# A change to a kernel

A Trainium2 kernel in raw Bass. Each change is traced through the code before it is run; then its result is given, and at the end why.

## The inputs

The reference program's inputs, by name, type and shape:

~~~text
x: float32 [2, 512, 128]
ctx_1024: float32 [2, 32, 128]
mask_BxSxS2_bf0: bool [2, 512, 32]
mask_BxS2_bf0: bool [2, 32]
mask_Bx1xSxS2_if1: int32 [2, 1, 512, 32]
L0_attn_qkv_w: float32 [384, 128]
L0_attn_qkv_b: float32 [384]
L0_attn_proj_w: float32 [128, 128]
L0_attn_proj_b: float32 [128]
L0_xattn_Wq: float32 [128, 128]
L0_xattn_bq: float32 [128]
L0_xattn_Wk: float32 [128, 128]
L0_xattn_bk: float32 [128]
L0_xattn_Wv: float32 [128, 128]
L0_xattn_bv: float32 [128]
L0_xattn_Wo: float32 [128, 128]
L0_xattn_bo: float32 [128]
L0_ffn_w1: float32 [512, 128]
L0_ffn_b1: float32 [512]
L0_ffn_w2: float32 [128, 512]
L0_ffn_b2: float32 [128]
L1_attn_Wq: float32 [128, 128]
L1_attn_Wk: float32 [128, 128]
L1_attn_Wv: float32 [128, 128]
L1_attn_Wo: float32 [128, 128]
L1_attn_bo: float32 [128]
L1_xattn_Wv: float32 [128, 128]
L1_xattn_Wk: float32 [128, 128]
L1_xattn_Wq: float32 [128, 128]
L1_xattn_Wo: float32 [128, 128]
L1_xattn_bo: float32 [128]
L1_ffn_W1: float32 [512, 128]
L1_ffn_b1: float32 [512]
L1_ffn_W2: float32 [128, 512]
L1_ffn_b2: float32 [128]
~~~

## The kernel

This version passes the check below. Parts that the changes do not touch are left out, as marked.

~~~python
from contextlib import ExitStack
import numpy as np
import concourse.bass as bass
from concourse import mybir
from concourse.alu_op_type import AluOpType as ALU
F32 = mybir.dt.float32
BF16 = mybir.dt.bfloat16
U8 = mybir.dt.uint8
I32 = mybir.dt.int32
ACT = mybir.ActivationFunctionType
AX = mybir.AxisListType
RMAX = bass.bass_isa.ReduceOp.max
RADD = bass.bass_isa.ReduceOp.add
B, S, D, H, S2, F = 2, 512, 128, 16, 32, 512
HD = D // H
P = 128
NT = B * S // P
TB = S // P
T = B * S
FC = F // P
SCALE = 1.0 / float(np.sqrt(HD))
ATTN = {0: 0, 1: 1, 3: 2, 4: 3}
TILED = {0: 0, 1: 1, 4: 2}
OUT_W = {0: "proj", 1: "xo0", 3: "ao", 4: "xo1"}
LAG = 4
ROUND = 1.5 * 2.0 ** 23
NEG = -1e30
W_AT = {}
# ... lines 29 to 33 left out
W_COLS = _c
C_AT = {"bq": 0, "bk": 1, "xbq": 2, "xbk": 3, "b1": 4}
C_COLS = 4 + FC
R_AT = {}
# ... lines 38 to 41 left out
R_COLS = _c
K_AT = {}
# ... lines 44 to 48 left out
K_COLS = _c
K_FIRST = K_AT["causal"][0]
QKV_W = 3 * D
def constants():
    k = np.zeros((P, K_COLS), np.float32)
    p = np.arange(P)
    def put(name, a):
        k[:, K_AT[name][0]:K_AT[name][1]] = a.reshape(P, -1)
    put("ident", np.eye(P))
    put("headblk", (p[:, None] // HD == p[None, :] // HD))
    put("head16", (p[:, None] // HD == np.arange(H)[None, :]))
    put("pairmask", (p[:, None] // HD % 2 == np.arange(2)[None, :])
        & ((p[:, None] < 16 * PRODUCTS) | ((p[:, None] // 16 == PRODUCTS) & (p[:, None] % HD < 3))))
    put("causal", np.where(p[None, :] > p[:, None], NEG, 0.0))
    put("causalT", np.where(p[:, None] > p[None, :], NEG, 0.0))
    hk = np.arange(H * S2)
    put("blkK", (p[:, None] // HD == hk[None, :] // S2))
    v = np.zeros((P, 4, D + H))
    for j in range(4):
        v[:, j, :D] = (p[None, :] // HD == 4 * j + p[:, None] // S2)
        v[:, j, D:] = (np.arange(H)[None, :] == 4 * j + p[:, None] // S2)
    put("blkV", v)
    put("rep", np.where(p[:, None] < S2, p[:, None] == hk[None, :] % S2, 0.0))
    return k
PRODUCTS = 6
STACKS = ((0, 3, 0, 0), (3, 2, 0, 1), (5, 1, 0, 2))
PAIRS = H // 2
ROWS1 = 16 * PRODUCTS
ROWS2 = ROWS1 + 16
COL1 = {3: 0, 2: 512, 0: 896, 1: 1024}
COL2 = {0: 0, 1: 512, 3: 896, 2: 1024}
HEADW = 1280
NH = B * H
QUAD = 4
EW = 32
LEAD = 6
def build(nc, x, xT, wT, cols, rows, consts, ctxT, w1, w2, g1, g2, m0, m1, out):
    ctx = ExitStack()
    with ctx:
        def sb(name, shape, dt=F32):
            return ctx.enter_context(nc.sbuf_tensor(name, shape, dt))
        names = {}
        def sem(name):
            if name not in names:
                names[name] = ctx.enter_context(nc.semaphore(name))
            return names[name]
        ps = ctx.enter_context(nc.psum_tensor("ps", [P, 8, 512], F32))
        bounce = nc.dram_tensor("bounce", (2, B, P, 3, S), BF16, kind="Internal").ap()
        def bank(n):
            return ps[:, n, :]
        W = sb("W", [P, W_COLS])
        C = sb("C", [P, C_COLS])
        R = sb("R", [P, R_COLS])
        K = sb("K", [P, K_COLS])
        XTQ = sb("XTQ", [P, 3 * T])
        XT = [XTQ[:, i * T:(i + 1) * T] for i in range(2)]
        QT = XTQ[:, 2 * T:3 * T]
        PE_ = XTQ[:, 0:2 * HEADW].rearrange("p (a n) -> p a n", a=2)
        X = [sb(f"X{i}", [P, NT, D]) for i in range(2)]
        XB = sb("XB", [P, NT, D])
        RES = sb("RES", [P, NT, D])
# ... lines 110 to 117 left out
        ATT = sb("ATT", [P, NT, D])
        ATTT = sb("ATTT", [P, T])
# ... lines 120 to 124 left out
        HH = sb("HH", [P, FC * T])
        QKV = HH[:, 0:NT * 3 * D].rearrange("p (t c) -> p t c", t=NT)
        KS = HH[:, :].bitcast(BF16).rearrange("p (h n) -> p h n", h=PAIRS)
        scratch = sb("scratch", [P, 3 * T])
        KT, QE, KE = (scratch[:, i * T:(i + 1) * T] for i in range(3))
        SS = scratch[:, 0:T].rearrange("p (a h k) -> p a h k", a=2, h=H)
        PP = scratch[:, T:2 * T].rearrange("p (a n) -> p a n", a=2)
        PT = scratch[:, 2 * T:3 * T].rearrange("p (a n) -> p a n", a=2)
        parts = scratch[:, :].bitcast(BF16).rearrange("p (a c n) -> p a c n", a=2, c=3)
        QC, KC = parts[:, 0], parts[:, 1]
        KUall = [sb(f"KU{u}", [P, PAIRS * T], BF16) for u in range(2)]
        KU = [a[:, :].rearrange("p (h n) -> p h n", h=PAIRS) for a in KUall]
        HQ = KUall[0][:, 0:FC * T]
        XQ = KUall[0][:, 4 * T:5 * T]
        XQT = KUall[0][:, 5 * T:6 * T]
        xqf = KUall[0][:, 6 * T:8 * T].bitcast(F32)
        WNAMES = ("w1n", "w2n", "g1n", "g2n")
        WN = {n: KUall[1][:, 2 * F * i:2 * F * (i + 1)].bitcast(F32) for i, n in enumerate(WNAMES)}
        WQ = {n: KUall[1][:, F * (8 + i):F * (9 + i)] for i, n in enumerate(WNAMES)}
# ... lines 144 to 157 left out
        CT = sb("CT", [P, B * S2])
        CR = sb("CR", [P, B, 4, S2])
        xk = sb("xk", [P, 2, B * S2])
        KB = sb("KB", [P, 2, B, H, S2])
        VB = sb("VB", [P, 2, B, 4, D + H])
# ... lines 163 to 169 left out
        MB = sb("MB", [S2, 2, T], BF16)
# ... lines 171 to 173 left out
        VA = sb("VA", [P, NT, H, EW])
        QS = sb("QS", [P, PAIRS, T], BF16)
        negm = sb("negm", [P, NT, H])
        nrest = sb("nrest", [P, TB, QUAD])
        NS = sb("NS", [P, NT, H, HD], BF16)
        OT = sb("OT", [P, S])
        rz = sb("rz", [P, 2, TB, QUAD])
        WQT = {n: sb(n + "t", [P, F], BF16) for n in WN}
# ... lines 182 to 186 left out
        fs = sb("fs", [P, 16])
        fall = sb("fall", [P, 2])
        HQT = sb("HQT", [P, 2, F], BF16)
# ... lines 190 to 197 left out
        def w(name):
            return W[:, W_AT[name][0]:W_AT[name][1]]
        def row(name):
            return R[:, R_AT[name][0]:R_AT[name][1]]
        def k(name):
            return K[:, K_AT[name][0]:K_AT[name][1]]
        def tile(t, n=P):
            return slice(t * n, (t + 1) * n)
        def batch(b):
            return slice(b * TB, (b + 1) * TB)
        def heads(a):
            return a.unsqueeze(2).to_broadcast([P, a.shape[1], HD])
        def split(a, n):
            return a.rearrange("p (a b) -> p a b", b=n)
        block = ctx.enter_context(nc.Block())
        @block.sync
        def _(sp):
            sp.dma_start(XT[0][:, :], xT).then_inc(sem("xT_loaded"), 16)
            sp.dma_start(w("qkv"), wT[:, 0:QKV_W]).then_inc(sem("qkv_loaded"), 16)
            sp.dma_start(C[:, :], cols).then_inc(sem("cols_loaded"), 16)
            sp.dma_start(row("qkv_b"), rows[0:QKV_W].partition_broadcast(P)).then_inc(sem("qkvb_loaded"), 16)
            sp.dma_start(K[:, 0:K_FIRST], consts[:, 0:K_FIRST]).then_inc(sem("consts0_loaded"), 16)
            sp.dma_start(X[0][:, :, :], x.rearrange("b (t p) d -> p (b t) d", p=P)).then_inc(sem("x_loaded"), 16)
            sp.dma_start(W[:, QKV_W:W_COLS], wT[:, QKV_W:W_COLS]).then_inc(sem("w_loaded"), 16)
            sp.dma_start(CT[:, :], ctxT).then_inc(sem("ctx_loaded"), 16)
            sp.dma_start(R[:, QKV_W:R_COLS], rows[QKV_W:R_COLS].partition_broadcast(P)).then_inc(sem("rows_loaded"), 16)
            sp.dma_start(K[:, K_FIRST:K_COLS], consts[:, K_FIRST:K_COLS]).then_inc(sem("consts_loaded"), 16)
            sp.dma_start(mwords[:, :], m0).then_inc(sem("m0_loaded"), 16)
            sp.dma_start(mraw1[:, :], m1).then_inc(sem("m1_loaded"), 16)
            for n, a in (("w1n", w1), ("w2n", w2), ("g1n", g1), ("g2n", g2)):
                src = a.rearrange("(j p) d -> p j d", p=P) if a.shape[0] == F else a
                dst = split(WN[n][:, :], D) if a.shape[0] == F else WN[n][:, :]
                sp.dma_start(dst, src).then_inc(sem(n + "_loaded"), 16)
            sp.wait_ge(sem("ks_ones"), 1)
            for b in range(B):
                sl = slice(b * S, (b + 1) * S)
                for n, (name, src, dst) in enumerate((("q", QC, QS), ("k", KC, KS))):
                    sp.wait_ge(sem(f"{name}_split"), b + 1)
                    sp.dma_start(bounce[n, b, :, :, :], src[:, :, sl]).then_inc(sem(f"{name}_out{b}"), 16)
                for n, (name, src, dst) in enumerate((("q", QC, QS), ("k", KC, KS))):
                    sp.wait_ge(sem(f"{name}_out{b}"), 16)
                    stored = bounce[n, b, :, :, :].rearrange("(h r) c n -> c r h n", r=16)
                    for at, count, part_q, part_k in STACKS:
                        for i in range(count):
                            part = part_q + i if n == 0 else part_k
                            sp.dma_start(dst[16 * (at + i):16 * (at + i) + 16, :, sl], stored[part, :, :, :]
                                         ).then_inc(sem(f"{name}_stacked{b}"), 16)
            for b in range(B):
                sp.wait_ge(sem(f"ln_applied{b}"), 6)
                sp.dma_start(out[b].rearrange("(t p) d -> p t d", p=P), X[0][:, b * TB:(b + 1) * TB, :]
                             ).then_inc(sem("stored"), 16)
            sp.wait_ge(sem("stored"), 16 * B)
        @block.gpsimd
        def _(pool):
            chain = [0]
            def step(ins):
                chain[0] += 1
                ins.then_inc(sem("pool_step"), 1)
                pool.wait_ge(sem("pool_step"), chain[0])
            nc.gpsimd.memset(half[:, :], -0.5).then_inc(sem("half_set"), 1)
            nc.gpsimd.memset(ones[:, :], 1.0).then_inc(sem("ones_set"), 1)
            nc.gpsimd.memset(NS[:, :, :, :], 0.0).then_inc(sem("ns_cleared"), 1)
            nc.gpsimd.memset(eps1[:, :], 1e-6).then_inc(sem("eps_set"), 1)
            step(nc.gpsimd.memset(VA[:, :, :, :], 0.0))
            nc.gpsimd.memset(VA[:, :, :, HD:HD + 1], 1.0).then_inc(sem("va_ones"), 1)
            pool.wait_ge(sem("consts0_loaded"), 16)
            nc.gpsimd.tensor_copy(identB[:, :], k("ident")).then_inc(sem("identB_ready"), 1)
            pool.wait_ge(sem("ctx_loaded"), 16)
            for b in range(B):
                last = nc.gpsimd.tensor_copy(CR[:, b, :, :], CT[:, tile(b, S2)].unsqueeze(1).to_broadcast([P, 4, S2]))
            last.then_inc(sem("ctxrep_ready"), 1)
            pool.wait_ge(sem("consts_loaded"), 16)
            nc.gpsimd.tensor_copy(causalB[:, :], k("causal"))
            nc.gpsimd.tensor_copy(causalTB[:, :], k("causalT")).then_inc(sem("causal_ready"), 1)
            nc.gpsimd.tensor_copy(repB[:, :], k("rep")[0:S2, :]).then_inc(sem("rep_ready"), 1)
            pool.wait_ge(sem("rows_loaded"), 16)
            pool.wait_ge(sem("x_loaded"), 16)
            nc.gpsimd.tensor_tensor(XB[:, :, :], X[0][:, :, :], row("res0").unsqueeze(1).to_broadcast([P, NT, D]),
                                    ALU.add).then_inc(sem("xb_ready"), B)
            pool.wait_ge(sem("m0_loaded"), 16)
            pool.wait_ge(sem("m1_loaded"), 16)
            step(nc.gpsimd.tensor_copy(padf[:, :], mpad[:, :]))
            for b in range(B):
                sl = slice(b * S, (b + 1) * S)
                step(nc.gpsimd.tensor_scalar(mf[:, sl], mraw0[:, sl], padf[:, b:b + 1], NEG, ALU.add, ALU.mult))
            step(nc.gpsimd.tensor_copy(MB[:, 0, :], mf[:, :]))
            step(nc.gpsimd.tensor_scalar(mf[:, :], mraw1[:, :], 0.0, -1e20, ALU.is_equal, ALU.mult))
            nc.gpsimd.tensor_copy(MB[:, 1, :], mf[:, :]).then_inc(sem("masks_ready"), 1)
            def ln_pool(l):
                for b in range(B):
                    pool.wait_ge(sem("ln_var"), B * l + b + 1)
                    sl = batch(b)
                    power = nc.gpsimd.tensor_tensor(rstd[:, sl], varp[:, sl], half[:, sl], ALU.pow)
                    if b == 0:
                        step(power)
                        power = nc.gpsimd.tensor_tensor(nbias[:, sl], nmean[:, sl], rstd[:, sl], ALU.mult)
                    power.then_inc(sem("ln_rstd"), 1)
                if l in (0, 2, 3, 4):
                    for b in range(B):
                        pool.wait_ge(sem(f"ln_applied{b}"), l + 1)
                        nc.gpsimd.tensor_tensor(XB[:, batch(b), :], X[(l + 1) % 2][:, batch(b), :],
                                                row(f"res{l + 1}").unsqueeze(1).to_broadcast([P, TB, D]),
                                                ALU.add).then_inc(sem("xb_ready"), 1)
            def integers(n, g, scales, ternary):
                for j in range(scales):
                    sl = slice(j * F // scales, (j + 1) * F // scales)
                    last = nc.gpsimd.tensor_scalar(wtmp[:, sl], WN[g][:, sl], winv[:, n + j:n + j + 1], ROUND, ALU.mult, ALU.add)
                step(last)
                if ternary:
                    step(nc.gpsimd.tensor_scalar(wtmp[:, :], wtmp[:, :], ROUND + 1.0, ROUND - 1.0, ALU.min, ALU.max))
                nc.gpsimd.tensor_scalar(WQ[g][:, :], wtmp[:, :], ROUND, None, ALU.subtract).then_inc(sem(g + "_quantised"), 1)
                pool.wait_ge(sem(g + "_quantised"), 1)
            for n in range(2):
                pool.wait_ge(sem("gabs_ready"), n + 1)
                nc.gpsimd.partition_all_reduce(gall[:, n:n + 1], gsum[:, n:n + 1], P, RADD).then_inc(sem("gall_ready"), 1)
            pool.wait_ge(sem("half_set"), 1)
            for n, g, scales in ((0, "w1n", FC), (FC, "w2n", 1)):
                pool.wait_ge(sem(g + "_scaled"), 1)
                integers(n, g, scales, False)
            ln_pool(0)
            pool.wait_ge(sem("g1n_scaled"), 1)
            integers(5, "g1n", 1, True)
            pool.wait_ge(sem("g2n_scaled"), 1)
            integers(6, "g2n", 1, True)
            ln_pool(1)
            pool.wait_ge(sem("xmax_ready"), 1)
            nc.gpsimd.partition_all_reduce(fall[:, 0:1], fs[:, 0:1], P, RMAX).then_inc(sem("xall_ready"), 1)
            pool.wait_ge(sem("hmax_ready"), 1)
            nc.gpsimd.partition_all_reduce(fall[:, 1:2], fs[:, 1:2], P, RMAX).then_inc(sem("hall_ready"), 1)
            pool.wait_ge(sem("hq_ready"), FC)
            nc.gpsimd.memset(KS[ROWS1:P, :, :], 1.0).then_inc(sem("ks_ones"), 1)
            pool.wait_ge(sem("ks_ones"), 1)
            for l in range(2, 6):
                ln_pool(l)
        @block.scalar
        def _(act):
            def ln_apply(l):
                act.wait_ge(sem("ln_rstd"), B * l + 1)
                for t in range(TB):
                    last = nc.scalar.activation(X[(l + 1) % 2][:, t, :], RES[:, t, :], ACT.Identity,
                                                bias=nbias[:, t:t + 1], scale=rstd[:, t:t + 1])
                last.then_inc(sem("ln_applied0"), 1)
            def weights_copy(first):
                for n in (first, first + 1):
                    act.wait_ge(sem("wT_psum"), n + 1)
                    nc.scalar.copy(WQT[WNAMES[n]][:, :], bank(n).bitcast(BF16)[:, 0:F]).then_inc(sem("wT_ready"), 1)
            def xt_copy(l, b):
                act.wait_ge(sem("xT_psum"), B * (l - 1) + b + 1)
                nc.scalar.copy(XT[l % 2][:, b * S:(b + 1) * S], bank(4 + b)).then_inc(sem("xT_ready"), 1)
            def att_copy(l, b):
                act.wait_ge(sem("attT_psum"), B * ATTN[l] + b + 1)
                nc.scalar.copy(ATTT[:, b * S:(b + 1) * S], bank(4 + b)).then_inc(sem("attT_ready"), 1)
            def cross(l, n):
                for b in range(B):
                    xt_copy(l, b)
                    act.wait_ge(sem("xq_psum"), B * n + b + 1)
                    nc.scalar.activation(QT[:, b * S:(b + 1) * S], bank(4 + b), ACT.Identity,
                                         bias=C[:, 2:3] if n == 0 else 0.0).then_inc(sem("xq_ready"), 1)
                for t in range(NT):
                    act.wait_ge(sem("xs_shifted"), NT * n + t + 1)
# ... lines 358 to 382 left out
            for n in range(2):
                act.wait_ge(sem("xk_psum"), 2)
                nc.scalar.activation(xk[:, n, :], ps[:, 7, n * 64:n * 64 + 64], ACT.Identity,
                                     bias=C[:, 3:4] if n == 0 else 0.0).then_inc(sem("xk_ready"), 1)
            act.wait_ge(sem("eps_set"), 1)
            for b in range(B):
# ... lines 389 to 457 left out
        def _(dve):
            chain = [0]
            def step(ins):
                chain[0] += 1
                ins.then_inc(sem("dve_step"), 1)
                dve.wait_ge(sem("dve_step"), chain[0])
            def layer_norm(l, residual):
                for b in range(B):
                    residual(b)
                    for t in range(b * TB, (b + 1) * TB):
                        last = nc.vector.bn_stats(stats[:, t, :], RES[:, t, :])
                    step(last)
                    for t in range(b * TB, (b + 1) * TB):
                        last = nc.vector.bn_aggr(mv[:, t, :], stats[:, t, :])
                    step(last)
                    sl = batch(b)
                    if b == 0:
                        nc.vector.tensor_scalar(nmean[:, sl], mv[:, sl, 0], -1.0, None, ALU.mult)
                    nc.vector.tensor_scalar(varp[:, sl], mv[:, sl, 1], 1e-5, None, ALU.add).then_inc(sem("ln_var"), 1)
                dve.wait_ge(sem("ln_rstd"), B * l + 2)
                for t in range(TB, NT):
                    last = nc.vector.tensor_scalar(X[(l + 1) % 2][:, t, :], RES[:, t, :], mv[:, t, 0:1], rstd[:, t:t + 1],
                                                   ALU.subtract, ALU.mult)
                last.then_inc(sem("ln_applied1"), 1)
            def attn_residual(l, order):
                def residual(b):
                    dve.wait_ge(sem("y_psum"), B * l + b + 1)
                    dve.wait_ge(sem("xb_ready"), B * order + b + 1)
                    step(nc.vector.tensor_tensor(RES[:, batch(b), :], split(bank(4 + b), D), XB[:, batch(b), :], ALU.add))
                return residual
            def cross(l, n):
                for t in range(NT + 3):
                    if t < NT:
# ... lines 491 to 495 left out
                        nc.vector.tensor_tensor(SS[:, t % 2, :, :], s3, xmax[:, t, :].unsqueeze(2).to_broadcast([P, H, S2]),
                                                ALU.subtract).then_inc(sem("xs_shifted"), 1)
                    if t >= 3:
                        u = t - 3
# ... lines 500 to 505 left out
                        nc.vector.tensor_tensor(split(ATT[:, u, :], HD), split(o[:, 0:D], HD), heads(xz[:, u % 2, :]),
                                                ALU.mult).then_inc(sem("att_ready"), 1)
            def int8_scales(n, by_chunk, at):
                dve.wait_ge(sem(n + "_loaded"), 16)
                c = FC if by_chunk else 1
                step(nc.vector.tensor_reduce(wam[:, at:at + c], split(WN[n][:, :], F // c), AX.X, ALU.max,
                                             apply_absolute_value=True))
                step(nc.vector.tensor_scalar(ws[:, at:at + c], wam[:, at:at + c], 1e-8, 1.0 / 127.0, ALU.max, ALU.mult))
                nc.vector.reciprocal(winv[:, at:at + c], ws[:, at:at + c]).then_inc(sem(n + "_scaled"), 1)
            def ternary_sums():
                for n, g in enumerate(("g1n", "g2n")):
                    dve.wait_ge(sem(g + "_loaded"), 16)
                    nc.vector.tensor_reduce(gsum[:, n:n + 1], WN[g][:, :], AX.X, ALU.add, apply_absolute_value=True
                                            ).then_inc(sem("gabs_ready"), 1)
            def ternary_scales():
                for n, g in enumerate(("g1n", "g2n")):
                    dve.wait_ge(sem("gall_ready"), n + 1)
                    step(nc.vector.tensor_scalar(ws[:, 5 + n:6 + n], gall[:, n:n + 1], 1.0 / (F * D), 1e-5, ALU.mult, ALU.max))
                    nc.vector.reciprocal(winv[:, 5 + n:6 + n], ws[:, 5 + n:6 + n]).then_inc(sem(g + "_scaled"), 1)
            def block_keys():
                dve.wait_ge(sem("consts_loaded"), 16)
                for n in range(2):
                    dve.wait_ge(sem("xk_ready"), n + 1)
                    for b in range(B):
                        last = nc.vector.tensor_tensor(KB[:, n, b, :, :], split(k("blkK"), S2),
                                                       xk[:, n, tile(b, S2)].unsqueeze(1).to_broadcast([P, H, S2]), ALU.mult)
                    last.then_inc(sem("kb_ready"), 1)
# ... lines 533 to 546 left out
            for t in range(NT):
                dve.wait_ge(sem("qkv_psum"), t + 1)
                nc.vector.tensor_tensor(QKV[:, t, :], ps[:, 4 + t % 4, 0:3 * D], row("qkv_b"), ALU.add).then_inc(sem("qkv_biased"), 1)
            dve.wait_ge(sem("consts0_loaded"), 16)
            for b in range(B):
# ... lines 552 to 557 left out
                nc.vector.scalar_tensor_tensor(wden[:, b, :, :], k("head16").unsqueeze(1).to_broadcast([P, 2, H]), 1e-6,
                                               wden[:, b, :, :], ALU.mult, ALU.add).then_inc(sem("wden_ready"), 1)
            for b in range(B):
                dve.wait_ge(sem("den_psum"), b + 1)
# ... lines 562 to 577 left out
            for b in range(B):
                dve.wait_ge(sem("con_psum"), b + 1)
                step(nc.vector.tensor_scalar(alloc_in[:, b, :], ps[:, 2 + b, 0:TB * H], 1e-6, 1.0, ALU.add, ALU.min))
                nc.vector.tensor_scalar(alloc_in[:, b, :], alloc_in[:, b, :], -1.0, None, ALU.max).then_inc(sem("con_clipped"), 1)
            for b in range(B):
                dve.wait_ge(sem("comp_ready"), b + 1)
# ... lines 584 to 599 left out
            for b in range(B):
                dve.wait_ge(sem("fo_psum"), b + 1)
                nc.vector.tensor_tensor(ATT[:, b * TB:(b + 1) * TB, :].rearrange("p t (h d) -> p (t h) d", d=HD),
                                        split(bank(b), HD), heads(fa[:, b, :]), ALU.mult).then_inc(sem("att_ready"), TB)
            ternary_scales()
            layer_norm(0, attn_residual(0, 0))
# ... lines 606 to 609 left out
            step(nc.vector.tensor_reduce(fs[:, 0:1], X[0][:, :, :], AX.XY, ALU.max))
            nc.vector.tensor_copy(fs[:, 2:3], fs[:, 0:1]).then_inc(sem("xmax_ready"), 1)
            dve.wait_ge(sem("xall_ready"), 1)
            step(nc.vector.tensor_scalar(fs[:, 4:5], fall[:, 0:1], 1e-8, 1.0 / 255.0, ALU.max, ALU.mult))
            step(nc.vector.reciprocal(fs[:, 5:6], fs[:, 4:5]))
            dve.wait_ge(sem("xT_ready"), B * 1 + 2)
            step(nc.vector.tensor_scalar(xqf[:, :], XT[0][:, :], fs[:, 5:6], 0.0, ALU.mult, ALU.max))
            nc.vector.tensor_scalar(XQT[:, :], xqf[:, :], ROUND, ROUND, ALU.add, ALU.subtract).then_inc(sem("xint_ready"), 1)
            step(nc.vector.tensor_scalar(sc1[:, :], ws[:, 0:FC], fs[:, 4:5], None, ALU.mult))
            step(nc.vector.reciprocal(isc1[:, :], sc1[:, :]))
            step(nc.vector.tensor_tensor(bq1[:, :], C[:, 4:4 + FC], isc1[:, :], ALU.mult))
            step(nc.vector.tensor_scalar(bq1[:, :], bq1[:, :], ROUND, ROUND, ALU.add, ALU.subtract))
            nc.vector.tensor_tensor(bq1[:, :], bq1[:, :], sc1[:, :], ALU.mult).then_inc(sem("f1_scales"), 1)
            for n in range(FC * B):
                j, b = n // B, n % B
                dve.wait_ge(sem("fh_ready"), n + 1)
                last = nc.vector.tensor_reduce(hmax[:, n:n + 1], HH[:, j * T + b * S:j * T + (b + 1) * S], AX.X, ALU.max)
            step(last)
            step(nc.vector.tensor_reduce(fs[:, 1:2], hmax[:, :], AX.X, ALU.max))
            nc.vector.tensor_copy(fs[:, 3:4], fs[:, 1:2]).then_inc(sem("hmax_ready"), 1)
            dve.wait_ge(sem("hall_ready"), 1)
            step(nc.vector.tensor_scalar(fs[:, 6:7], fall[:, 1:2], 1e-8, 1.0 / 255.0, ALU.max, ALU.mult))
            step(nc.vector.reciprocal(fs[:, 7:8], fs[:, 6:7]))
            for j in range(FC):
                sl = slice(j * T, (j + 1) * T)
                step(nc.vector.tensor_scalar(HH[:, sl], HH[:, sl], fs[:, 7:8], ROUND, ALU.mult, ALU.add))
                nc.vector.tensor_scalar(HQ[:, sl], HH[:, sl], ROUND, 255.0, ALU.subtract, ALU.min).then_inc(sem("hq_ready"), 1)
            dve.wait_ge(sem("srow_psum"), 1)
            step(nc.vector.tensor_scalar(srow[:, :], ps[:, 4, 0:D], fs[:, 6:7], None, ALU.mult))
            step(nc.vector.reciprocal(irow[:, :], srow[:, :]))
            step(nc.vector.tensor_tensor(brow[:, :], row("res2"), irow[:, :], ALU.mult))
            step(nc.vector.tensor_scalar(brow[:, :], brow[:, :], ROUND, ROUND, ALU.add, ALU.subtract))
            step(nc.vector.tensor_tensor(brow[:, :], brow[:, :], srow[:, :], ALU.mult))
            step(nc.vector.tensor_tensor(XB[:, :, :], X[0][:, :, :], brow[:, :].unsqueeze(1).to_broadcast([P, NT, D]), ALU.add))
            def ffn_residual(b):
                dve.wait_ge(sem("y_psum"), B * 2 + b + 1)
                step(nc.vector.tensor_tensor(RES[:, batch(b), :], split(bank(6 + b), D),
                                             srow[:, :].unsqueeze(1).to_broadcast([P, TB, D]), ALU.mult))
                step(nc.vector.tensor_tensor(RES[:, batch(b), :], RES[:, batch(b), :], XB[:, batch(b), :], ALU.add))
            layer_norm(2, ffn_residual)
            for b in range(B):
                sl = slice(b * S, (b + 1) * S)
                for n, (name, C3) in enumerate((("q", QC), ("k", KC))):
                    dve.wait_ge(sem(f"{name}_high"), b + 1)
                    if b:
                        dve.wait_ge(sem(f"{name}_split"), b)
                    else:
                        dve.wait_ge(sem("ln_applied1"), 3)
                    nc.vector.tensor_tensor(rest[:, n, :], bank(2 * n + b), C3[:, 0, sl], ALU.subtract
                                            ).then_inc(sem(f"{name}_rest"), 1)
                for n, (name, C3) in enumerate((("q", QC), ("k", KC))):
                    dve.wait_ge(sem(f"{name}_middle"), b + 1)
                    dve.wait_ge(sem(f"{name}_rest"), b + 1)
                    nc.vector.tensor_tensor(C3[:, 2, sl], rest[:, n, :], C3[:, 1, sl], ALU.subtract
                                            ).then_inc(sem(f"{name}_split"), 1)
            for b in range(B):
                dve.wait_ge(sem("av_psum"), b + 1)
                nc.vector.tensor_copy(VA[:, b * TB:(b + 1) * TB, :, 0:HD].rearrange("p t h d -> p (t h) d"),
                                      split(bank(6 + b), HD)).then_inc(sem("va_ready"), 1)
            def mask_keys(b):
                sl = slice(b * S, (b + 1) * S)
                dve.wait_ge(sem(f"k_stacked{b}"), 16 * PRODUCTS)
                if b == 0:
                    dve.wait_ge(sem("ks_ones"), 1)
                for u in range(2):
                    nc.vector.tensor_scalar(KU[u][:, :, sl], KS[:, :, sl], k("pairmask")[:, u:u + 1], None, ALU.mult
                                            ).then_inc(sem("ku_ready"), 1)
            def head_maxima(n):
                b, h = n // H, n % H
                dve.wait_ge(sem("s_psum"), n + 1)
                at = 3 * (n % 2) if n < LEAD else 0
                flat = ps[:, at:at + 3, :].rearrange("p a b -> p (a b)")
                for i in range(TB):
                    last = nc.vector.tensor_reduce(negm[:, b * TB + i, h:h + 1], flat[:, COL1[i]:COL1[i] + P * (i + 1)],
                                                   AX.X, ALU.max, negate=True)
                last.then_inc(sem("max_ready"), 1)
            def split_maxima(g):
                dve.wait_ge(sem("max_ready"), QUAD * (g + 1))
                b, h = g * QUAD // H, g * QUAD % H
                m = negm[:, b * TB:(b + 1) * TB, h:h + QUAD]
                high, middle, low = (NS[:, b * TB:(b + 1) * TB, h:h + QUAD, c] for c in range(3))
                step(nc.vector.tensor_copy(high, m))
                step(nc.vector.tensor_tensor(nrest[:, :, :], m, high, ALU.subtract))
                step(nc.vector.tensor_copy(middle, nrest[:, :, :]))
                nc.vector.tensor_tensor(low, nrest[:, :, :], middle, ALU.subtract).then_inc(sem("ns_ready"), 1)
            def normalise(g):
                dve.wait_ge(sem("oT_psum"), g + 1)
                b, h = g * QUAD // H, g * QUAD % H
                o = bank(6 + g % 2).rearrange("p (t j e) -> p t j e", t=TB, j=QUAD)
                step(nc.vector.reciprocal(rz[:, g % 2, :, :], o[:, :, :, HD]))
                for t in range(TB):
                    last = nc.vector.tensor_tensor(split(ATT[:, b * TB + t, h * HD:(h + QUAD) * HD], HD), o[:, t, :, 0:HD],
                                                   heads(rz[:, g % 2, t, :]), ALU.mult)
                last.then_inc(sem("quad_ready"), 1)
            dve.wait_ge(sem("ns_cleared"), 1)
            mask_keys(0)
            for n in range(NH + LEAD + 3):
                if n < NH:
                    head_maxima(n)
                    if n % QUAD == QUAD - 1:
                        split_maxima(n // QUAD)
                    if n == 1:
                        mask_keys(1)
                if n >= LEAD + 2 and (n - LEAD - 2) % QUAD == QUAD - 1:
                    normalise((n - LEAD - 2) // QUAD)
            layer_norm(3, attn_residual(3, 2))
            cross(4, 1)
            layer_norm(4, attn_residual(4, 3))
            dve.wait_ge(sem("ln_applied0"), 5)
            dve.wait_ge(sem("ln_applied1"), 5)
            step(nc.vector.tensor_reduce(tsc[:, 0, :], X[1][:, :, :], AX.X, ALU.max, apply_absolute_value=True))
            step(nc.vector.tensor_scalar(tsc[:, 0, :], tsc[:, 0, :], 1e-5, 1.0 / 127.0, ALU.max, ALU.mult))
            step(nc.vector.reciprocal(tsc[:, 1, :], tsc[:, 0, :]))
            step(nc.vector.tensor_scalar(tsc[:, 0, :], tsc[:, 0, :], ws[:, 5:6], None, ALU.mult))
            for t in range(NT):
                last = nc.vector.tensor_scalar(xqf[:, tile(t)], X[1][:, t, :], tsc[:, 1, t:t + 1], ROUND, ALU.mult, ALU.add)
            step(last)
            nc.vector.tensor_scalar(XQ[:, :], xqf[:, :], ROUND, 127.0, ALU.subtract, ALU.min).then_inc(sem("gx_ready"), 1)
            for pair in range(NT // 2 + 1):
                if pair < NT // 2:
                    for t in (2 * pair, 2 * pair + 1):
                        dve.wait_ge(sem("gh_psum"), t + 1)
                        nc.vector.scalar_tensor_tensor(HH[:, t * F:(t + 1) * F], bank(t % 4), tsc[:, 0, t:t + 1], row("g_b1"),
                                                       ALU.mult, ALU.add).then_inc(sem("gh_biased"), 1)
                if pair >= 1:
                    u = 2 * (pair - 1)
# ... lines 736 to 747 left out
            def ternary_residual(b):
                dve.wait_ge(sem("gy_psum"), TB * (b + 1))
                dve.wait_ge(sem("xb_ready"), B * 4 + b + 1)
                for t in range(b * TB, (b + 1) * TB):
                    last = nc.vector.scalar_tensor_tensor(RES[:, t, :], ps[:, 6 + b, tile(t % TB)], tsc[:, 2, t:t + 1],
                                                          XB[:, t, :], ALU.mult, ALU.add)
                step(last)
            layer_norm(5, ternary_residual)
        @block.tensor
        def _(pe):
            mm = nc.tensor.matmul
            def project(dst, name, src, b):
                return mm(dst, w(name), src[:, b * S:(b + 1) * S], start=True, stop=True)
            def transpose_att(l, b):
                if l == 3:
                    pe.wait_ge(sem("quad_ready"), H // QUAD * (b + 1))
                else:
                    pe.wait_ge(sem("att_ready"), NT * TILED[l] + TB * (b + 1))
                for i in range(TB):
                    last = nc.tensor.transpose(bank(4 + b)[:, tile(i)], ATT[:, b * TB + i, :], k("ident"))
                last.then_inc(sem("attT_psum"), 1)
            def project_out(l, b):
                pe.wait_ge(sem("attT_ready"), B * ATTN[l] + b + 1)
                for i in range(TB):
                    last = mm(bank(4 + b)[:, tile(i)], ATTT[:, tile(b * TB + i)], w(OUT_W[l]), start=True, stop=True)
                last.then_inc(sem("y_psum"), 1)
            def attention_tail(l):
                for b in range(B):
                    transpose_att(l, b)
                for b in range(B):
                    project_out(l, b)
            def transpose_x(l, b):
                pe.wait_ge(sem(f"ln_applied{b}"), l)
                for i in range(TB):
                    last = nc.tensor.transpose(bank(4 + b)[:, tile(i)], X[l % 2][:, b * TB + i, :], k("ident"))
                last.then_inc(sem("xT_psum"), 1)
            def queries(l, n, b):
                transpose_x(l, b)
                pe.wait_ge(sem("xT_ready"), B * (l - 1) + b + 1)
                project(bank(4 + b), f"xq{n}", XT[l % 2], b).then_inc(sem("xq_psum"), 1)
# ... lines 788 to 894 left out
            transpose_x(2, 0)
            transpose_x(2, 1)
            pe.wait_ge(sem("wT_ready"), 2)
            pe.wait_ge(sem("xint_ready"), 1)
            for n in range(FC * B):
                j, b = n // B, n % B
                if n == 2:
                    pe.wait_ge(sem("wT_ready"), 4)
                if n >= 4:
                    pe.wait_ge(sem("fh_ready"), n - 3)
                mm(bank(n % 4), WQT["w1n"][:, tile(j)], XQT[:, b * S:(b + 1) * S], start=True, stop=True).then_inc(sem("fh_psum"), 1)
            mm(ps[:, 4, 0:D], ws[:, FC:FC + 1].to_broadcast([P, P]), k("ident"), start=True, stop=True).then_inc(sem("srow_psum"), 1)
            pe.wait_ge(sem("hq_ready"), FC)
            for b in range(B):
                for i in range(TB):
                    t = b * TB + i
                    for j in range(FC):
                        last = mm(bank(6 + b)[:, tile(i)], HQ[:, j * T + t * P:j * T + (t + 1) * P], WQT["w2n"][:, tile(j)],
                                  start=(j == 0), stop=(j == FC - 1))
                last.then_inc(sem("y_psum"), 1)
            for b in range(B):
                transpose_x(3, b)
                pe.wait_ge(sem("xT_ready"), B * 2 + b + 1)
                project(bank(b), "aq", XT[1], b).then_inc(sem("aq_psum"), 1)
                project(bank(2 + b), "ak", XT[1], b).then_inc(sem("ak_psum"), 1)
                for i in range(TB):
                    last = mm(bank(6 + b)[:, tile(i)], XT[1][:, tile(b * TB + i)], w("av"), start=True, stop=True)
# ... lines 922 to 927 left out
            def first_pass(n):
# ... lines 929 to 931 left out
                if n >= 2:
                    pe.wait_ge(sem("max_ready"), n - 1 if n < LEAD + 1 else n)
                at = 3 * (n % 2) if n < LEAD else 0
                flat = ps[:, at:at + 3, :].rearrange("p a b -> p (a b)")
# ... lines 936 to 941 left out
            def transpose_maxima(g):
                b, h = g * QUAD // H, g * QUAD % H
                pe.wait_ge(sem("ns_ready"), g + 1)
                if g >= 2:
                    pe.wait_ge(sem("quad_ready"), g - 1)
                for r in range(QUAD // 2):
                    for t in range(TB):
                        last = nc.tensor.transpose(split(bank(6 + g % 2).bitcast(BF16), S)[ROWS1:ROWS2, r, tile(t)],
                                                   NS[:, b * TB + t, h + 2 * r:h + 2 * r + 2, :].rearrange("p u c -> p (u c)"),
                                                   identB[:, :])
                last.then_inc(sem("negm_psum"), 1)
# ... lines 953 to 969 left out
            def weigh(c):
                b, h = c // H, c % H
                j = h % QUAD
                pe.wait_ge(sem("aexp_ready"), c + 1)
                for i in range(TB):
                    last = mm(bank(6 + c // QUAD % 2)[EW * j:EW * (j + 1), i * P:S], VA[:, b * TB + i, h, :],
                              PE_[:, c % 2, COL2[i]:COL2[i] + P * (TB - i)], start=(i == 0), stop=(i == TB - 1))
                last.then_inc(sem("pv_done"), 1)
            def transpose_outputs(g):
                pe.wait_ge(sem("o_ready"), g + 1)
                for t in range(TB):
                    last = nc.tensor.transpose(bank(6 + g % 2)[:, tile(t)], OT[:, tile(t)], k("ident"))
                last.then_inc(sem("oT_psum"), 1)
            for n in range(NH + LEAD + 3):
                c = n - LEAD
                if n < NH and n % H == 0:
                    pe.wait_ge(sem(f"q_stacked{n // H}"), 16 * PRODUCTS)
                    pe.wait_ge(sem("ku_ready"), 2 * (n // H + 1))
                if c >= -1 and (c + 1) % QUAD == 0 and c + 1 < NH:
                    transpose_maxima((c + 1) // QUAD)
                if n < NH:
                    first_pass(n)
                if 0 <= c < NH:
                    second_pass(c)
                if 0 <= c - 1 < NH:
                    weigh(c - 1)
                if c >= 2 and (c - 2) % QUAD == QUAD - 1:
                    transpose_outputs((c - 2) // QUAD)
            attention_tail(3)
            cross(4, 1)
# ... lines 1000 to 1004 left out
            for t in range(NT + LAG + 1):
# ... lines 1006 to 1009 left out
                if LAG <= t < NT + LAG:
# ... lines 1011 to 1014 left out
                    for j in range(FC):
                        last = nc.tensor.transpose(bank(4 + u % 2).bitcast(BF16)[:, tile(j)], HQ[:, u * F + j * P:u * F + (j + 1) * P],
                                                   identB[:, :])
                    last.then_inc(sem("ghT_psum"), 1)
                if t >= LAG + 1:
                    u = t - LAG - 1
                    pe.wait_ge(sem("ghT_ready"), u + 1)
                    for j in range(FC):
                        last = mm(bank(6 + u // TB)[:, tile(u % TB)], HQT[:, u % 2, tile(j)], WQT["g2n"][:, tile(j)],
                                  start=(j == 0), stop=(j == FC - 1))
                    last.then_inc(sem("gy_psum"), 1)
def kernel(**inputs):
    import concourse.bacc as _bacc
    from concourse.bass_utils import run_bass_kernel_spmd as _run
    a = {n: np.asarray(v) for n, v in inputs.items()}
    order = ("L0_attn_qkv_w", "L0_attn_proj_w", "L0_xattn_Wq", "L0_xattn_Wk", "L0_xattn_Wv", "L0_xattn_Wo",
             "L1_attn_Wq", "L1_attn_Wk", "L1_attn_Wv", "L1_attn_Wo", "L1_xattn_Wq", "L1_xattn_Wk", "L1_xattn_Wv", "L1_xattn_Wo")
    qkv_b = a["L0_attn_qkv_b"]
    cols = np.stack([qkv_b[0:D], qkv_b[D:2 * D], a["L0_xattn_bq"], a["L0_xattn_bk"]]
                    + [a["L0_ffn_b1"][j * P:(j + 1) * P] for j in range(FC)], axis=1)
    rows = np.concatenate([qkv_b, a["L0_xattn_bv"], a["L0_attn_proj_b"], a["L0_xattn_bo"], a["L0_ffn_b2"],
                           a["L1_attn_bo"], a["L1_xattn_bo"], a["L1_ffn_b2"], a["L1_ffn_b1"]])
    arrays = {
        "x": a["x"],
        "xT": a["x"].reshape(T, D).T,
        "wT": np.concatenate([a[n].T for n in order], axis=1),
        "cols": cols,
        "rows": rows,
        "consts": constants(),
        "ctxT": a["ctx_1024"].reshape(B * S2, D).T,
        "w1": a["L0_ffn_w1"], "w2": a["L0_ffn_w2"], "g1": a["L1_ffn_W1"], "g2": a["L1_ffn_W2"],
        "m0": np.ascontiguousarray(np.concatenate([a["mask_BxSxS2_bf0"].reshape(T, S2).T, a["mask_BxS2_bf0"].T,
# ... lines 1047 to 1051 left out
    for name, v in arrays.items():
        v = np.ascontiguousarray(v)
        fed["in_" + name] = v
        aps.append(nc.dram_tensor("in_" + name, v.shape, mybir.dt.from_np(v.dtype), kind="ExternalInput").ap())
    out = nc.dram_tensor("out_0", (B, S, D), F32, kind="ExternalOutput").ap()
# ... lines 1057 to 1060 left out
~~~

## The check

Each version is built for the chip and then run in the instruction-level simulator with its race detector on. The run must end, and the outputs must be finite and agree with the reference within bounds. A version can fail by a data race, a semaphore race, a deadlock, NaN or inf, wrong values, a read of memory that it has not written, or a refusal by the build. The simulator fills memory that was never written with NaN and refuses most reads of bytes that still belong to an earlier tile.

## Change 1, to the kernel above

~~~diff
--- before.py
+++ after.py
@@ -71,7 +71,8 @@
     put("rep", np.where(p[:, None] < S2, p[:, None] == hk[None, :] % S2, 0.0))
     return k
 PRODUCTS = 6
-STACKS = ((0, 3, 0, 0), (3, 2, 0, 1), (5, 1, 0, 2))
+K_STACKS = ((0, 3), (3, 2), (5, 1))
+K_READS = len(K_STACKS)
 PAIRS = H // 2
 ROWS1 = 16 * PRODUCTS
 ROWS2 = ROWS1 + 16
@@ -93,7 +94,8 @@
                 names[name] = ctx.enter_context(nc.semaphore(name))
             return names[name]
         ps = ctx.enter_context(nc.psum_tensor("ps", [P, 8, 512], F32))
-        bounce = nc.dram_tensor("bounce", (2, B, P, 3, S), BF16, kind="Internal").ap()
+        bounceQ = nc.dram_tensor("bounceQ", (B, PRODUCTS * P, S), BF16, kind="Internal").ap()
+        bounceK = nc.dram_tensor("bounceK", (B, 3 * P, S), BF16, kind="Internal").ap()
         def bank(n):
             return ps[:, n, :]
         W = sb("W", [P, W_COLS])
@@ -231,17 +233,23 @@
             sp.wait_ge(sem("ks_ones"), 1)
             for b in range(B):
                 sl = slice(b * S, (b + 1) * S)
-                for n, (name, src, dst) in enumerate((("q", QC, QS), ("k", KC, KS))):
-                    sp.wait_ge(sem(f"{name}_split"), b + 1)
-                    sp.dma_start(bounce[n, b, :, :, :], src[:, :, sl]).then_inc(sem(f"{name}_out{b}"), 16)
-                for n, (name, src, dst) in enumerate((("q", QC, QS), ("k", KC, KS))):
-                    sp.wait_ge(sem(f"{name}_out{b}"), 16)
-                    stored = bounce[n, b, :, :, :].rearrange("(h r) c n -> c r h n", r=16)
-                    for at, count, part_q, part_k in STACKS:
-                        for i in range(count):
-                            part = part_q + i if n == 0 else part_k
-                            sp.dma_start(dst[16 * (at + i):16 * (at + i) + 16, :, sl], stored[part, :, :, :]
-                                         ).then_inc(sem(f"{name}_stacked{b}"), 16)
+                first = 0
+                for part, signal in enumerate(("q_high", "q_middle", "q_split")):
+                    sp.wait_ge(sem(signal), b + 1)
+                    times = 3 - part
+                    sp.dma_start(bounceQ[b, first * P:(first + times) * P, :].rearrange("(s p) n -> p s n", p=P),
+                                 QC[:, part:part + 1, sl].to_broadcast([P, times, S])).then_inc(sem(f"q_out{b}"), 16)
+                    first += times
+                sp.wait_ge(sem("k_split"), b + 1)
+                sp.dma_start(bounceK[b].rearrange("(c p) n -> p c n", p=P), KC[:, :, sl]).then_inc(sem(f"k_out{b}"), 16)
+                sp.wait_ge(sem(f"q_out{b}"), 16 * 3)
+                sp.dma_start(QS[0:ROWS1, :, sl], bounceQ[b].rearrange("(r h) n -> r h n", h=PAIRS)
+                             ).then_inc(sem(f"q_stacked{b}"), 16)
+                sp.wait_ge(sem(f"k_out{b}"), 16)
+                for at, count in K_STACKS:
+                    sp.dma_start(KS[16 * at:16 * (at + count), :, sl],
+                                 bounceK[b, 0:count * P, :].rearrange("(r h) n -> r h n", h=PAIRS)
+                                 ).then_inc(sem(f"k_stacked{b}"), 16)
             for b in range(B):
                 sp.wait_ge(sem(f"ln_applied{b}"), 6)
                 sp.dma_start(out[b].rearrange("(t p) d -> p t d", p=P), X[0][:, b * TB:(b + 1) * TB, :]
@@ -292,6 +300,11 @@
                         step(power)
                         power = nc.gpsimd.tensor_tensor(nbias[:, sl], nmean[:, sl], rstd[:, sl], ALU.mult)
                     power.then_inc(sem("ln_rstd"), 1)
+                if l == 2:
+                    pool.wait_ge(sem("hq_ready"), B)
+                    pool.wait_ge(sem("ln_rstd"), B * l + B)
+                    nc.gpsimd.memset(KS[ROWS1:P, :, :], 1.0).then_inc(sem("ks_ones"), 1)
+                    pool.wait_ge(sem("ks_ones"), 1)
                 if l in (0, 2, 3, 4):
                     for b in range(B):
                         pool.wait_ge(sem(f"ln_applied{b}"), l + 1)
@@ -324,9 +337,6 @@
             nc.gpsimd.partition_all_reduce(fall[:, 0:1], fs[:, 0:1], P, RMAX).then_inc(sem("xall_ready"), 1)
             pool.wait_ge(sem("hmax_ready"), 1)
             nc.gpsimd.partition_all_reduce(fall[:, 1:2], fs[:, 1:2], P, RMAX).then_inc(sem("hall_ready"), 1)
-            pool.wait_ge(sem("hq_ready"), FC)
-            nc.gpsimd.memset(KS[ROWS1:P, :, :], 1.0).then_inc(sem("ks_ones"), 1)
-            pool.wait_ge(sem("ks_ones"), 1)
             for l in range(2, 6):
                 ln_pool(l)
         @block.scalar
@@ -630,10 +640,15 @@
             dve.wait_ge(sem("hall_ready"), 1)
             step(nc.vector.tensor_scalar(fs[:, 6:7], fall[:, 1:2], 1e-8, 1.0 / 255.0, ALU.max, ALU.mult))
             step(nc.vector.reciprocal(fs[:, 7:8], fs[:, 6:7]))
-            for j in range(FC):
-                sl = slice(j * T, (j + 1) * T)
-                step(nc.vector.tensor_scalar(HH[:, sl], HH[:, sl], fs[:, 7:8], ROUND, ALU.mult, ALU.add))
-                nc.vector.tensor_scalar(HQ[:, sl], HH[:, sl], ROUND, 255.0, ALU.subtract, ALU.min).then_inc(sem("hq_ready"), 1)
+            for b in range(B):
+                for j in range(FC):
+                    sl = slice(j * T + b * S, j * T + (b + 1) * S)
+                    last = nc.vector.tensor_scalar(HH[:, sl], HH[:, sl], fs[:, 7:8], ROUND, ALU.mult, ALU.add)
+                step(last)
+                for j in range(FC):
+                    sl = slice(j * T + b * S, j * T + (b + 1) * S)
+                    last = nc.vector.tensor_scalar(HQ[:, sl], HH[:, sl], ROUND, 255.0, ALU.subtract, ALU.min)
+                last.then_inc(sem("hq_ready"), 1)
             dve.wait_ge(sem("srow_psum"), 1)
             step(nc.vector.tensor_scalar(srow[:, :], ps[:, 4, 0:D], fs[:, 6:7], None, ALU.mult))
             step(nc.vector.reciprocal(irow[:, :], srow[:, :]))
@@ -666,14 +681,16 @@
                 dve.wait_ge(sem("av_psum"), b + 1)
                 nc.vector.tensor_copy(VA[:, b * TB:(b + 1) * TB, :, 0:HD].rearrange("p t h d -> p (t h) d"),
                                       split(bank(6 + b), HD)).then_inc(sem("va_ready"), 1)
-            def mask_keys(b):
+            def mask_keys(chunk):
+                b, r = chunk // (PAIRS // 2), 2 * (chunk % (PAIRS // 2))
                 sl = slice(b * S, (b + 1) * S)
-                dve.wait_ge(sem(f"k_stacked{b}"), 16 * PRODUCTS)
-                if b == 0:
+                dve.wait_ge(sem(f"k_stacked{b}"), 16 * K_READS)
+                if chunk == 0:
                     dve.wait_ge(sem("ks_ones"), 1)
                 for u in range(2):
-                    nc.vector.tensor_scalar(KU[u][:, :, sl], KS[:, :, sl], k("pairmask")[:, u:u + 1], None, ALU.mult
-                                            ).then_inc(sem("ku_ready"), 1)
+                    last = nc.vector.tensor_scalar(KU[u][:, r:r + 2, sl], KS[:, r:r + 2, sl], k("pairmask")[:, u:u + 1], None,
+                                                   ALU.mult)
+                last.then_inc(sem("ku_ready"), 1)
             def head_maxima(n):
                 b, h = n // H, n % H
                 dve.wait_ge(sem("s_psum"), n + 1)
@@ -702,14 +719,15 @@
                                                    heads(rz[:, g % 2, t, :]), ALU.mult)
                 last.then_inc(sem("quad_ready"), 1)
             dve.wait_ge(sem("ns_cleared"), 1)
-            mask_keys(0)
+            for chunk in range(2):
+                mask_keys(chunk)
             for n in range(NH + LEAD + 3):
                 if n < NH:
                     head_maxima(n)
                     if n % QUAD == QUAD - 1:
                         split_maxima(n // QUAD)
-                    if n == 1:
-                        mask_keys(1)
+                    if n < PAIRS - 2:
+                        mask_keys(n + 2)
                 if n >= LEAD + 2 and (n - LEAD - 2) % QUAD == QUAD - 1:
                     normalise((n - LEAD - 2) // QUAD)
             layer_norm(3, attn_residual(3, 2))
@@ -904,8 +922,8 @@
                     pe.wait_ge(sem("fh_ready"), n - 3)
                 mm(bank(n % 4), WQT["w1n"][:, tile(j)], XQT[:, b * S:(b + 1) * S], start=True, stop=True).then_inc(sem("fh_psum"), 1)
             mm(ps[:, 4, 0:D], ws[:, FC:FC + 1].to_broadcast([P, P]), k("ident"), start=True, stop=True).then_inc(sem("srow_psum"), 1)
-            pe.wait_ge(sem("hq_ready"), FC)
-            for b in range(B):
+            for b in range(B):
+                pe.wait_ge(sem("hq_ready"), b + 1)
                 for i in range(TB):
                     t = b * TB + i
                     for j in range(FC):
@@ -983,8 +1001,9 @@
             for n in range(NH + LEAD + 3):
                 c = n - LEAD
                 if n < NH and n % H == 0:
-                    pe.wait_ge(sem(f"q_stacked{n // H}"), 16 * PRODUCTS)
-                    pe.wait_ge(sem("ku_ready"), 2 * (n // H + 1))
+                    pe.wait_ge(sem(f"q_stacked{n // H}"), 16)
+                if n < NH and n % 4 == 0:
+                    pe.wait_ge(sem("ku_ready"), n // 4 + 1)
                 if c >= -1 and (c + 1) % QUAD == 0 and c + 1 < NH:
                     transpose_maxima((c + 1) // QUAD)
                 if n < NH:
@@ -1027,6 +1046,8 @@
     import concourse.bacc as _bacc
     from concourse.bass_utils import run_bass_kernel_spmd as _run
     a = {n: np.asarray(v) for n, v in inputs.items()}
+    for n in ("L1_attn_Wq", "L1_attn_Wk"):
+        a[n] = a[n].reshape(PAIRS, 2 * HD, D).transpose(1, 0, 2).reshape(D, D)
     order = ("L0_attn_qkv_w", "L0_attn_proj_w", "L0_xattn_Wq", "L0_xattn_Wk", "L0_xattn_Wv", "L0_xattn_Wo",
              "L1_attn_Wq", "L1_attn_Wk", "L1_attn_Wv", "L1_attn_Wo", "L1_xattn_Wq", "L1_xattn_Wk", "L1_xattn_Wv", "L1_xattn_Wo")
     qkv_b = a["L0_attn_qkv_b"]
~~~

### Trace

1. Hunks in order.
   - `STACKS` becomes `K_STACKS` and `K_READS` = 3.
   - `bounce` splits into `bounceQ` (B, 768, S) and `bounceK` (B, 384, S).
   - The SP loop stores Q parts with repeats, then loads `QS` with one DMA and `KS` with three.
   - The `ks_ones` memset moves into `ln_pool(2)`.
   - The DVE quantisation of `HH` into `HQ` runs by batch; `hq_ready` ends at 2, not 4.
   - `mask_keys` takes 8 chunks of two pairs; `ku_ready` ends at 8.
   - PE waits on `hq_ready`, `q_stacked` and `ku_ready` change.
   - The host permutes the rows of `L1_attn_Wq` and `L1_attn_Wk`.

2. Row layout. The host does `reshape(PAIRS, 2 * HD, D).transpose(1, 0, 2)`, so new row 8r+h is old row 16h+r. `wT` takes `a[n].T` and the matmul gives W @ xT, so projected partition 8r+h holds old channel 16h+r. A store puts slot s, channel p at bounce row 128s+p. The load `"(r h) n -> r h n"` with h=8 sends row 128s+8r+h to partition 16s+r, pair h. Old code put channel 16h+r at partition 16·slot+r, pair h. The same place results. The host edit precedes the `order` concatenation. The printed `cols` and `rows` carry no Q or K bias of L1, so nothing else there needs permuting.

3. Do the product pairs still match? Q: `first` runs 0, 3, 5 with `times` 3, 2, 1, so slots hold q0 q0 q0 q1 q1 q2. K: `(0, 3)` gives k0 k1 k2 at slots 0–2, `(3, 2)` gives k0 k1 at 3–4, `(5, 1)` gives k0 at 5. Products: 00, 01, 02, 10, 11, 20. Old: 00, 10, 20, 01, 11, 02. The same six, in another order of summation. Parity by `p // HD % 2` inside each 16 rows is unchanged.

4. Shapes. `QC[:, part:part+1, sl]` is [P, 1, S], broadcast to [P, times, S]; the destination `"(s p) n -> p s n"` has the same shape and names each row once. A repeated source is allowed: the Trainium skill's DMA page says a source may repeat, while a destination element must be named once. The load is [96, 8, 512] on both sides; K loads are [48, 8, 512], [32, 8, 512] and [16, 8, 512]. Partitions stay in dim 0 on SBUF. Runs are 1 KiB, far below the descriptor limit.

5. Can SP read a Q part before it exists? Part 0 waits `q_high`, part 1 `q_middle`, part 2 `q_split`, each at b+1. DVE uses `f"{name}_high"` and `f"{name}_middle"` at b+1 before reading `C3[:, 0, sl]` and `C3[:, 1, sl]`, so those names stand for those bytes; it writes `C3[:, 2, sl]` before `q_split`. The ACT producers are left out, but DVE's waits show their meaning. For b=1 new writes take other columns of `QC`, so a store of b=0 in flight is not overwritten.

6. DRAM. Three stores add 16 each to `q_out{b}` and the reader waits for 48, so no partial mixture can satisfy it: 48 needs all three in full. `k_out{b}` has one DMA and a wait for 16. The loads follow these waits. `q_stacked{b}` has one DMA and PE waits for 16; `k_stacked{b}` has three and DVE waits for `16 * K_READS` = 48. Each batch has its own semaphores and bounce rows. All counts agree.

7. May the moved memset hit live `HH` bytes? `KS` is all of `HH`. Quantisation now writes, per batch, four scaled slices, `step(last)`, four `HQ` slices and one increment. The second increment follows the last read of `HH`. The pool waits `hq_ready` ≥ 2 before writing partitions 96–127, and SP waits `ks_ones` before the K loads. Earlier slices in each group rely on the strict FIFO queue of VectorE, and the last one's completion covers them, as in-order execution gives; the step wait separates `HH` write from read.

8. Does the move create a cycle? `ln_pool(2)` first waits `ln_var` 5 and 6. Those need FFN matmuls, `hq_ready` and DVE residuals, none of which waits for `ks_ones`. Pool's own `ln_rstd` increments total 2 per layer, so after layer 2 the count is 6 = `B * l + B`. The memset then runs, before the `XB` additions that wait for `ln_applied` 3. ACT and DVE get `ln_rstd` beforehand. SP and `mask_keys` wait later for `ks_ones`. No edge leads back.

9. PE in the FFN. For b=0 it waits `hq_ready` 1 and reads `HQ` columns j·1024+t·128 with t=0..3, precisely 0–511 of each j. For b=1, value 2 and columns 512–1023. DVE's writing of batch 1 meanwhile is disjoint. `srow_psum` is issued before this loop, so DVE's wait is met. Banks 6 and 7 are unchanged.

10. Key chunks. Chunk 0 gives b=0, r=0; chunk 3 r=6; chunk 4 b=1, r=0; chunk 7 r=6. Two run before the loop, then n=0..5 run 2..7: all eight. PE at n=0 waits for 1, n=4 for 2, n=12 for 4, n=16 for 5, n=28 for 8. Pair h holds channels 16h..16h+15, heads 2h and 2h+1, so heads 4c..4c+3 need pairs 2c and 2c+1, which chunk c writes. Later second passes use heads already waited for. The exact slices in `first_pass` and `second_pass` are left out; the channel layout fixes the pair.

11. Does chunking deadlock? PE n=8 needs `ku_ready` 3, which DVE issues after `head_maxima(0)`; n=16 needs 5, issued after `head_maxima(2)`. Chunk 4 waits `k_stacked1`, which needs DVE's `k_split` 2, issued before the loop. SP for b=1 waits only for `q_high`, `q_middle`, those splits and its own stores. PE's limit `max_ready` is met by DVE in step. It closes.

12. Do `KU` writes collide with older aliases? `KUall[0]` held `HQ`; the PE reads of it precede `y_psum`, which precedes layer norm 2, the projections, `k_split` and the K loads. Chunk writes for batch 1 lie in columns that PE does not read before n=16. The pairmask operand and `KS` both start at partition 0, and outputs are bf16 in SBUF, legal for VectorE.

13. Unseen lines could still wait on the old `hq_ready` 4 or name `STACKS`; nothing printed does. The riskiest new access is SP's early read of `QC` part 0, closed by `sp.wait_ge(sem(signal), b + 1)`; next, the early PE read of `KU`, closed by `n // 4 + 1`. The forecast is that the version passes.

Verdict before the run: it passes the check (chance of passing: 88 in 100).

### Result

The version passed the check.

## Why change 1 passed

A near version failed with a data race:

~~~text
RaceCondition: Serialization hazard (Pool instruction with Q7 core 6 writing SBUF partitions 96-111 then Pool instruction with Q7 core 0 writing SBUF partitions 96-111): the earlier instruction is Pool instruction #56 and engine Pool is only synchronized with Pool instructions through #54 when the current instruction issues; two Q7 cores both reading, or both writing, the same 16 SBUF partitions at the same time can corrupt data and hang the Pool engine (seen on trn2 hardware). Make the Pool engine wait for the earlier instruction's completion before it issues the current one.
Earlier instruction:
[cut]
~~~

From that version to this one:

~~~diff
--- before.py
+++ after.py
@@ -303,4 +303,5 @@
                 if l == 2:
                     pool.wait_ge(sem("hq_ready"), B)
+                    pool.wait_ge(sem("ln_rstd"), B * l + B)
                     nc.gpsimd.memset(KS[ROWS1:P, :, :], 1.0).then_inc(sem("ks_ones"), 1)
                     pool.wait_ge(sem("ks_ones"), 1)
~~~

The place most easily broken is the moved `memset(KS[ROWS1:P, :, :], 1.0)`. It starts at partition 96, so its Q7 cores are counted from there, and it covers 96 to 127. In `ln_pool(2)` the Pool instruction just before it is the b=1 `ALU.pow`, which starts at partition 0 and is not passed through `step`; it only increments `ln_rstd`. For that power a different core serves partitions 96-111 than for the memset.

The line that keeps it right is `pool.wait_ge(sem("ln_rstd"), B * l + B)`: 2·2+2 = 6, reached only when both Pool increments of layers 0, 1 and 2 have landed, the last being that power.

The near version lacks only this line. Its message names Q7 core 6 and then core 0, both writing partitions 96-111, with Pool known complete only through #54 while #56 is open. Core 6 fits an operand starting at 0, core 0 one starting at 96. The instruction text is cut, so the pair is likely the power and the memset.

The deciding rule, a Pool wait between different cores on the same 16 partitions, comes from the message. The old kernel had `pool.wait_ge(sem("hq_ready"), FC)` between the second `partition_all_reduce` and the memset, and DVE raises `hq_ready` only after its wait for `hall_ready`, which that reduce increments.

On a chip. No chip run of this version is shown, and a pass in the simulator leaves that open.

The trace in hindsight. The forecast was right. Step 8 did the deciding count, "6 = `B * l + B`", but used it only to exclude a cycle; that the wait keeps Q7 cores off the same partitions was never said. Step 7 asked about the memset only through `HH` bytes, and step 13 ranked the `QC` read and `KU` as riskiest, passing over the memset.

Step 8 is right that "ACT and DVE get `ln_rstd` beforehand": they wait for 5 and 6, and Pool itself waits for 6 before it issues the memset, though no line makes their own work finish ahead of it.

The result settles, for the simulator, the doubts of steps 10 and 13 on left-out lines (`first_pass`, `second_pass`, other users of `hq_ready`). Step 5 also rested on left-out ACT producers.

To carry over. When a Pool instruction is moved next to another whose operand starts at a different partition, check that Pool waits for the earlier one's completion before issuing it, even if the two touch different tensors.
